# A change to a kernel

A Trainium2 kernel in Tile for eight cores. Each change is traced through the code before it is run; then its result is given, and at the end why.

## The inputs

From the reference program:

~~~python
kernel_name = 'mk_conv_seq_d1_conv_nhwc768_a81cee'
_drawn_inputs = setup_float32
def setup_float32(seed: int = 0):
    np.random.seed(seed)
    _w = jnp.asarray
    def _rec_inputs():
        import jax
        import jax.numpy as jnp
        _gk = jax.random.key(0)
        x = -4.65e-05 + 0.9999 * jax.random.normal(jax.random.fold_in(_gk, 1), (4, 128, 128, 768), jnp.float32)
        return x
    x = _rec_inputs()
    def _L0_conv_setup():
        import jax, jax.numpy as jnp
        import numpy as np
        B, H, W, C = (4, 128, 128, 768)
        NUM_BLOCKS = 8
        BLOCK = C // NUM_BLOCKS
        HSF = 1
        SCALE = 0.02
        LAMBD = 0.01
        HARD_FRAC = 1.0
        def softshrink(v, lambd):
            return jnp.where(v > lambd, v - lambd, jnp.where(v < -lambd, v + lambd, 0.0))
        key = jax.random.key(0)
        ks = jax.random.split(key, 5)
        return {'x': jax.random.normal(ks[0], (B, H, W, C), dtype=jnp.float32), 'w1': SCALE * jax.random.normal(ks[1], (2, NUM_BLOCKS, BLOCK, BLOCK * HSF), dtype=jnp.float32), 'b1': SCALE * jax.random.normal(ks[2], (2, NUM_BLOCKS, BLOCK * HSF), dtype=jnp.float32), 'w2': SCALE * jax.random.normal(ks[3], (2, NUM_BLOCKS, BLOCK * HSF, BLOCK), dtype=jnp.float32), 'b2': SCALE * jax.random.normal(ks[4], (2, NUM_BLOCKS, BLOCK), dtype=jnp.float32)}
    _L0_conv_all = _L0_conv_setup()
    _L0_conv_in = {k: v for k, v in _L0_conv_all.items() if k in ('w1', 'b1', 'w2', 'b2', )}
    del _L0_conv_all
    return {
        "x": x,
        "L0_conv_w1": _L0_conv_in["w1"],
        "L0_conv_b1": _L0_conv_in["b1"],
        "L0_conv_w2": _L0_conv_in["w2"],
        "L0_conv_b2": _L0_conv_in["b2"],
    }
def setup_float32(seed=0):
    import zlib
    import numpy as np
    out = dict(_drawn_inputs(seed))
    spreads = {}
    factors = {'L0_conv_b1': 8.0}
    for name, (base, spread) in spreads.items():
        noise = np.random.default_rng([zlib.crc32(name.encode()), seed]).standard_normal(out[name].shape)
        drawn = base * np.exp(spread * noise) if base else spread * noise
        out[name] = jnp.asarray(drawn.astype(out[name].dtype))
    for name, factor in factors.items():
        out[name] = (out[name] * factor).astype(out[name].dtype)
    return out
def setup_inputs():
    return {k: jnp.asarray(v).astype(jnp.bfloat16) for k, v in setup_float32(0).items()}
~~~

## The kernel

This version passes the check below.

~~~python
from contextlib import ExitStack
import ml_dtypes
import numpy as np
from concourse import mybir
from concourse.libnrt import PhysicalAddress, logical_to_physical_core_id
from concourse.kernels.custom_comms.operand import get_peer_info
BF = mybir.dt.bfloat16
F32 = mybir.dt.float32
ALU = mybir.AluOpType
AF = mybir.ActivationFunctionType
NARM = 128
NODE = 128
LAM = 0.01
B, H, W, C, BLK = 4, 128, 128, 768, 96
CH = 4
NCH = H // CH
NB = 6
LAG = 3
KG = 4
def input_shard_spec():
    eight = ("core_a", "core_b", "hbm")
    return {
        "x": (None, None, None, eight),
        "L0_conv_w1": (None, eight, None, None),
        "L0_conv_b1": (None, eight, None),
        "L0_conv_w2": (None, eight, None, None),
        "L0_conv_b2": (None, eight, None),
    }
def _core(arm, r):
    base = arm.logical - arm.logical % 8
    return PhysicalAddress.from_phys(logical_to_physical_core_id((base + r) % NODE, arm.node_id_4, trn_type="TRN2"))
def _mask(arm, r):
    return get_peer_info(_core(arm, r), _core(arm, 0)).peer_dma_mask
def _tables():
    n = np.arange(128)
    s = 1.0 / np.sqrt(128.0)
    k65 = np.arange(65)
    k63 = np.arange(1, 64)
    ang = lambda a, b: 2 * np.pi * np.outer(a, b) / 128.0
    fa = np.concatenate([np.cos(ang(n, k65)), -np.sin(ang(n, k63))], 1) * s
    c63, s63 = np.cos(ang(n, k63)), np.sin(ang(n, k63))
    c0, c64 = np.ones((128, 1)), np.cos(ang(n, np.array([64])))
    fbr = np.concatenate([c63, c0, -s63, c64], 1) * s
    fbi = np.concatenate([s63, c0, c63, -c64], 1) * s
    kh = np.concatenate([k63, [0], 128 - k63, [64]])
    cc = np.cos(ang(kh, n)) * s
    cs = -np.sin(ang(kh, n)) * s
    alpha = np.full(65, 2.0)
    alpha[0] = alpha[64] = 1.0
    wd = np.concatenate([alpha[:, None] * np.cos(ang(k65, n)), -2.0 * np.sin(ang(k63, n))], 0) * s
    return [t.astype(ml_dtypes.bfloat16) for t in (fa, fbr, fbi, cc, cs, wd, np.eye(128))]
class Unit:
    def __init__(self, tc, x, consts, pools, split):
        self.tc, self.nc, self.x = tc, tc.nc, x
        self.k = consts
        self.p = pools
        self.split = split
        self.turn = 0
        self.pend = []
    def load_later(self, b, gate=False):
        nc = self.nc
        xt = self.p["x"][b % len(self.p["x"])]
        if gate:
            nc.scalar.copy(xt[:, 0, 0:1], self.k["zero"][:, 0:1])
        nc.sync.dma_start(out=xt[:], in_=self.x[b].rearrange("h w c -> w h c"))
        return xt
    def warm(self, n):
        pw = self.bank([128, 2, 512], "pw")
        for i in range(n):
            self.nc.tensor.matmul(pw[:, i % 2, :], self.k["zero"][:, 0:128], self.k["zero"][:], start=True, stop=True)
    def fill(self, n):
        pw = self.p["pv"].tile([128, 512], F32, name="pw", tag="pv")
        for i in range(n):
            self.nc.tensor.matmul(pw[:], self.k["zero"][:, 0:128], self.k["zero"][:], start=True, stop=True)
    def bank(self, shape, name):
        return self.p["pb"].tile(shape, F32, name=name, tag="pb")
    def evac(self, i, out, in_, split=False):
        if (self.split or split) and i % 2:
            self.nc.vector.tensor_copy(out, in_)
        else:
            self.nc.scalar.copy(out, in_)
    def banks(self, i, name):
        p = self.p
        if i % 2 == 0:
            return [(p["pb"].tile([128, 8, 128], F32, name=name, tag="pb"), 0, 8, i // 2)]
        return [(p[t].tile([128, 4, 128], F32, name=name, tag=t), 4 * e, 4, e) for e, t in enumerate(("po", "pv"))]
    def fwd(self, g, k0, n, a):
        nc, k, p = self.nc, self.k, self.p
        pb = p["pb"].tile([128, KG, 2, 128], F32, name="pb", tag="pb")
        for j in range(n):
            kw = k0 + j
            nc.tensor.matmul(pb[0:96, j, 0, :], a[:, kw, :], k["fbr"][:], start=True, stop=True)
            im = a[:, 64 + kw, :] if 0 < kw < 64 else k["zero"][:, 0:96]
            nc.tensor.matmul(pb[0:96, j, 1, :], im, k["fbi"][:], start=True, stop=True)
        xg = k["xg"][g % len(k["xg"])]
        xb = p["xb"].tile([96, KG, 2, 128], BF, name="xb")
        nc.scalar.copy(xb[:, 0:n], pb[0:96, 0:n])
        nc.vector.tensor_copy(xg[0:96, 0:n, :, 63:128:64], xb[:, 0:n, :, 63:128:64])
        ins = [xb[:, 0:n, t].rearrange("p n (a s) -> p n a s", a=2)[:, :, :, 0:63] for t in range(2)]
        for half, op in ((0, ALU.add), (64, ALU.subtract)):
            nc.vector.tensor_tensor(xg[0:96, 0:n, :, half:half + 63], ins[0], ins[1], op)
        return xg
    def aside(self):
        if self.pend:
            self.pend.pop(0)()
    def mlp1(self, g, n, xg):
        nc, k, p = self.nc, self.k, self.p
        og = k["og"][g % len(k["og"])]
        for t, (wa, wp, wm) in enumerate((("wr0", "wi1n", "wr1"), ("wr1", "wr0", "wr0n"))):
            po = p["po"].tile([128, KG, 128], F32, name="po", tag="po")
            nc.tensor.matmul(po[0:96, 0:n], k[wa][:], xg[:, 0:n, 0, :], start=True, stop=False)
            nc.tensor.matmul(po[0:96, 0:n, 0:64], k[wp][0:96], xg[0:96, 0:n, 1, 0:64], start=False, stop=False)
            nc.tensor.matmul(po[0:96, 0:n, 64:128], k[wm][0:96], xg[0:96, 0:n, 1, 64:128], start=False, stop=True)
            nc.scalar.activation(og[0:96, t, 0:n], po[0:96, 0:n], AF.Relu)
        return og
    def mlp2(self, n, og, v):
        nc, k, p = self.nc, self.k, self.p
        for j0 in range(0, n, 2):
            m = min(2, n - j0)
            pv = p["pv"].tile([128, 2, 192], F32, name="pv", tag="pv")
            for j in range(m):
                nc.tensor.matmul(pv[:, j], og[:, 0, j0 + j, :], k["m2r"][:], start=True, stop=False)
                nc.tensor.matmul(pv[:, j], og[0:96, 1, j0 + j, :], k["m2i"][0:96], start=False, stop=True)
            self.evac(j0 // 2, v[:, j0:j0 + m].rearrange("p n r c -> p n (r c)"), pv[:, 0:m])
    def shrink(self, k0, n, v):
        nc = self.nc
        s = self.p["s"]
        t = self.p["t"].tile([128, 2 * KG, 2, BLK], BF, name="t")
        lo, hi = max(k0, 1), min(k0 + n, 64)
        ops = [lambda: nc.vector.tensor_scalar(t[:, 0:n], v[:, 0:n], -LAM, LAM, ALU.max, ALU.min)]
        for q in range(2):
            ops.append(lambda q=q: nc.vector.tensor_tensor(s[q][:, k0:k0 + n, :], v[:, 0:n, q], t[:, 0:n, q], ALU.subtract))
        if hi > lo:
            ops += [
                lambda: nc.vector.tensor_copy(s[0][:, 64 + lo:64 + hi, :], s[1][:, lo:hi, :]),
                lambda: nc.vector.tensor_scalar(s[1][:, 64 + lo:64 + hi, :], s[0][:, lo:hi, :], -1.0, None, ALU.mult),
            ]
        self.pend += ops
    def widths(self, j, xt, first):
        a = self.p["s"][0]
        parts = self.banks(j, "pa") if first else [(self.bank([128, 8, 128], "pa"), 0, 8, 0)]
        for pa, d, m, e in parts:
            c0 = 8 * j + d
            for i in range(m):
                self.nc.tensor.matmul(pa[:, i, :], xt[:, :, c0 + i], self.k["fa"][:], start=True, stop=True)
            self.evac(e, a[:, :, c0:c0 + m], pa[:].rearrange("p c s -> p s c"))
        if first and j == 5:
            self.warm(18)
    def modes(self):
        a = self.p["s"][0]
        groups = [(k0, KG) for k0 in range(0, 64, KG)] + [(64, 1)]
        ng = len(groups)
        f, o, v, start = {}, {}, None, 0
        for i in range(ng + 3):
            if 0 <= i - 2 < ng:
                o[i - 2] = self.mlp1(i - 2, groups[i - 2][1], f[i - 2])
            g = i - 3
            if g >= 0:
                k0, n = groups[g]
                if v is None:
                    v, start = self.p["v"].tile([128, 2 * KG, 2, BLK], BF, name="v"), k0
                d = k0 - start
                self.mlp2(n, o[g], v[:, d:d + n])
                if d or g >= ng - 3:
                    self.shrink(start, d + n, v)
                    v = None
            if i < ng:
                f[i] = self.fwd(i, *groups[i], a)
                for _ in range(2 + i % 2):
                    self.aside()
            else:
                while self.pend:
                    self.aside()
            yield i
        self.warm(9)
    def heights(self, j):
        nc, k = self.nc, self.k
        s, z = self.p["s"], self.p["s"][1]
        for pc, d, m, e in self.banks(j, "pc"):
            c0 = 8 * j + d
            for i in range(m):
                nc.tensor.matmul(pc[:, i, :], s[0][:, :, c0 + i], k["cc"][:], start=True, stop=False)
                nc.tensor.matmul(pc[:, i, :], s[1][:, :, c0 + i], k["cs"][:], start=False, stop=True)
            self.evac(e, z[:, :, c0:c0 + m], pc[:].rearrange("p c h -> p h c"))
    def spatial(self, xt, j, last):
        nc, k = self.nc, self.k
        z = self.p["s"][1]
        for pd, d, m, e in self.banks(j if last else 1, "pd"):
            pd = pd[:].rearrange("p (a q) s -> p a (q s)", q=4)[:, :, 0:384]
            h0 = 8 * j + d
            xv = xt[:, h0:h0 + m, :].rearrange("p (a h) c -> p a (h c)", h=4)
            act = e % 2 == 0 if last else j in (6, 13, 15)
            for i in range(m // 4):
                nc.tensor.matmul(pd[:, i], k["wd"][:], z[:, h0 + 4 * i:h0 + 4 * i + 4, :], start=True, stop=not act)
            if act:
                for i in range(m // 4):
                    nc.tensor.matmul(pd[:, i], k["eye"][:], xv[:, i], start=False, stop=True)
                nc.scalar.copy(xv, pd)
            else:
                nc.vector.tensor_tensor(xv, pd, xv, ALU.add)
    def run(self, rows, early):
        xts = self.p["x"]
        for b in range(B):
            done = 0
            def step():
                nonlocal done
                if b and done < H // 8:
                    self.spatial(xts[b - 1], done, False)
                    done += 1
                    rows(b - 1, 8 * done)
            for j in range(BLK // 8):
                self.widths(j, xts[b], b == 0)
                if j:
                    step()
            step()
            step()
            step()
            if b == 0:
                self.k["derive"]()
                self.warm(3)
            for i in self.modes():
                if i < 2:
                    step()
                    if b == 0:
                        self.fill(3)
                if b == 0 and i == 4:
                    early()
            for j in range(BLK // 8):
                self.heights(j)
        for j in range(H // 8):
            self.spatial(xts[B - 1], j, True)
            rows(B - 1, 8 * j + 8)
def _body_562f5b4a6fd3_kernel(tc, ins, outs):
    nc = tc.nc
    x, out = ins["x"], outs[0]
    w1, b1, w2, b2 = (ins["L0_conv_" + s] for s in ("w1", "b1", "w2", "b2"))
    pid = nc.partition_id()
    n_arr = CH * (3 * 16 + 4 * 8)
    with tc.sbuf_pool(name="const", bufs=1) as cp:
        k = {}
        xts = [cp.tile([128, H, BLK], BF, name=f"x{i}") for i in range(B)]
        ss = cp.tile([128, 2, 128, BLK], BF, name="ss")
        k["zero"] = cp.tile([128, 512], BF, name="zero")
        nc.vector.memset(k["zero"][:], 0.0)
        nc.scalar.activation(k["zero"][:, 0:1], k["zero"][:, 0:1], AF.Relu)
        names = ("fa", "fbr", "fbi", "cc", "cs", "wd", "eye")
        drams = [nc.inline_tensor(tab, name="tab_" + name) for name, tab in zip(names, _tables())]
        for name in names:
            k[name] = cp.tile([128, 128], BF, name=name)
        nc.sync.dma_start(out=k["fa"][:], in_=drams[0][:, :])
        for c0 in range(0, BLK, 48):
            nc.sync.dma_start(out=xts[0][:, :, c0:c0 + 48], in_=x[0, :, :, c0:c0 + 48].rearrange("h w c -> w h c"))
        for name, dram in list(zip(names, drams))[1:3]:
            nc.gpsimd.dma_start(out=k[name][:], in_=dram[:, :])
        for name, j in (("wr0", 0), ("wr1", 1)):
            k[name] = cp.tile([97, 96], BF, name=name)
            nc.gpsimd.dma_start(out=k[name][0:96, :], in_=w1[j, 0])
            nc.gpsimd.dma_start(out=k[name][96:97, :], in_=b1[j])
        k["m2r"] = cp.tile([97, 192], BF, name="m2r")
        k["m2i"] = cp.tile([97, 192], BF, name="m2i")
        for j in range(2):
            nc.gpsimd.dma_start(out=k["m2r"][0:96, 96 * j:96 * j + 96], in_=w2[j, 0])
            nc.gpsimd.dma_start(out=k["m2r"][96:97, 96 * j:96 * j + 96], in_=b2[j])
        for name, dram in list(zip(names, drams))[3:]:
            nc.gpsimd.dma_start(out=k[name][:], in_=dram[:, :])
        k["xg"], k["og"] = [], []
        for i in range(3):
            xg = cp.tile([97, KG, 2, 128], BF, name=f"xg{i}")
            nc.vector.memset(xg[96:97], 1.0)
            k["xg"].append(xg)
        for i in range(2):
            og = cp.tile([97, 2, KG, 128], BF, name=f"og{i}")
            nc.vector.memset(og[96:97], 1.0)
            k["og"].append(og)
        for name in ("wi1n", "wr0n"):
            k[name] = cp.tile([97, 96], BF, name=name)
        def derive():
            nc.vector.tensor_scalar(k["wi1n"][0:96, :], k["wr1"][0:96, :], -1.0, None, ALU.mult)
            nc.vector.tensor_scalar(k["wr0n"][0:96, :], k["wr0"][0:96, :], -1.0, None, ALU.mult)
            nc.vector.tensor_scalar(k["m2i"][0:96, 0:96], k["m2r"][0:96, 96:192], -1.0, None, ALU.mult)
            nc.vector.tensor_copy(k["m2i"][0:96, 96:192], k["m2r"][0:96, 0:96])
        k["derive"] = derive
        land = [cp.tile([128, CH, C], BF, name=f"land{i}") for i in range(NB)]
        with tc.collective(replica_groups=[list(range(8))], shared_outs=[l[:] for l in land], sems=2 * NB) as cc:
            arr, cred = cc.sems[:NB], cc.sems[NB:]
            def pools(stack):
                return {
                    "x": xts,
                    "ss": ss,
                    "s": [ss[:, 0], ss[:, 1]],
                    "xb": stack.enter_context(tc.sbuf_pool(name="xb", bufs=2)),
                    "t": stack.enter_context(tc.sbuf_pool(name="t", bufs=1)),
                    "v": stack.enter_context(tc.sbuf_pool(name="v", bufs=2)),
                    "pb": stack.enter_context(tc.psum_pool(name="pb", bufs=2)),
                    "po": stack.enter_context(tc.psum_pool(name="po", bufs=2)),
                    "pv": stack.enter_context(tc.psum_pool(name="pv", bufs=2)),
                }
            with tc.If(pid == 0) as cmp:
                with ExitStack() as st:
                    p = pools(st)
                    u = Unit(tc, x, k, p, True)
                    u.warm(30)
                    cc.wait_entry_barrier(synchronizes=[l[:] for l in land])
                    total = B * NCH
                    nxt = 0
                    def rows(b, h):
                        nonlocal nxt
                        while nxt < (b * H + h) // CH:
                            n, slot = nxt, land[nxt % NB]
                            h0 = (n % NCH) * CH
                            cc.wait_inc(arr[n % NB], n_arr, acquire=[slot[:]], block_collective=True)
                            nc.gpsimd.tensor_copy(slot[:, :, 0:BLK], xts[b][:, h0:h0 + CH, :])
                            nc.sync.dma_start(out=out[b, h0:h0 + CH].rearrange("h w c -> w h c"), in_=slot[:])
                            old = n - LAG
                            if old >= 0 and old + NB < total:
                                cc.remote_sem_update_broadcast(cred[old % NB], release=[land[old % NB][:]])
                                cc.wait_inc(cred[old % NB], 2, block_collective=True)
                            nxt += 1
                    u.run(rows, lambda: [u.load_later(b, b == 1) for b in range(1, B)])
            with cmp.Else():
                with ExitStack() as st:
                    p = pools(st)
                    u = Unit(tc, x, k, p, True)
                    u.warm(30)
                    nxt = 0
                    def rows(b, h):
                        nonlocal nxt
                        while nxt < (b * H + h) // CH:
                            n, h0 = nxt, (nxt % NCH) * CH
                            slot = land[n % NB]
                            if n >= NB:
                                cc.wait_inc(cred[n % NB], 2, acquire=[slot[:]], block_collective=True)
                            for arm in tc.SwitchCoreId([mybir.EngineType.Pool], n=NARM):
                                r = arm.logical % 8
                                if r == 0:
                                    continue
                                pa = _core(arm, 0)
                                for q in range(CH):
                                    cc.remote_dma(slot[:, q, r * BLK:(r + 1) * BLK], xts[b][:, h0 + q, :],
                                                  remote_sem=arr[n % NB], pid=pa.pnc, routing_id=pa.rid,
                                                  dma_engine_mask=_mask(arm, r))
                            nxt += 1
                    u.run(rows, lambda: [u.load_later(b, b == 1) for b in range(1, B)])
def kernel(tc, ins, outs):
    with tc.manual_schedule():
        _body_562f5b4a6fd3_kernel(tc, ins, outs)
~~~

## The check

Each version is built for the chip and then run in the instruction-level simulator with its race detector on. The run must end, and the outputs must be finite and agree with the reference within bounds. A version can fail by a data race, a semaphore race, a deadlock, NaN or inf, wrong values, a read of memory that it has not written, or a refusal by the build. The simulator fills memory that was never written with NaN and refuses most reads of bytes that still belong to an earlier tile. Tile gives a tile its slot at its first write; tiles of one tag take their slots in the order in which the code first writes them, while other ready work may be reordered; a deadlock over slots is found when the kernel is built.

## Change 1, to the kernel above

~~~diff
--- before.py
+++ after.py
@@ -57,6 +57,7 @@
         self.split = split
         self.turn = 0
         self.pend = []
+        self.late = []
     def load_later(self, b, gate=False):
         nc = self.nc
         xt = self.p["x"][b % len(self.p["x"])]
@@ -113,7 +114,7 @@
             nc.tensor.matmul(po[0:96, 0:n, 64:128], k[wm][0:96], xg[0:96, 0:n, 1, 64:128], start=False, stop=True)
             nc.scalar.activation(og[0:96, t, 0:n], po[0:96, 0:n], AF.Relu)
         return og
-    def mlp2(self, n, og, v):
+    def mlp2(self, n, og, v, tail):
         nc, k, p = self.nc, self.k, self.p
         for j0 in range(0, n, 2):
             m = min(2, n - j0)
@@ -121,8 +122,8 @@
             for j in range(m):
                 nc.tensor.matmul(pv[:, j], og[:, 0, j0 + j, :], k["m2r"][:], start=True, stop=False)
                 nc.tensor.matmul(pv[:, j], og[0:96, 1, j0 + j, :], k["m2i"][0:96], start=False, stop=True)
-            self.evac(j0 // 2, v[:, j0:j0 + m].rearrange("p n r c -> p n (r c)"), pv[:, 0:m])
-    def shrink(self, k0, n, v):
+            self.evac(0 if tail else j0 // 2, v[:, j0:j0 + m].rearrange("p n r c -> p n (r c)"), pv[:, 0:m])
+    def shrink(self, k0, n, v, tail):
         nc = self.nc
         s = self.p["s"]
         t = self.p["t"].tile([128, 2 * KG, 2, BLK], BF, name="t")
@@ -130,7 +131,12 @@
         ops = [lambda: nc.vector.tensor_scalar(t[:, 0:n], v[:, 0:n], -LAM, LAM, ALU.max, ALU.min)]
         for q in range(2):
             ops.append(lambda q=q: nc.vector.tensor_tensor(s[q][:, k0:k0 + n, :], v[:, 0:n, q], t[:, 0:n, q], ALU.subtract))
-        if hi > lo:
+        if tail and hi > lo:
+            self.late += [
+                lambda: nc.scalar.copy(s[0][:, 64 + lo:64 + hi, :], s[1][:, lo:hi, :]),
+                lambda: nc.scalar.mul(s[1][:, 64 + lo:64 + hi, :], s[0][:, lo:hi, :], -1.0),
+            ]
+        elif hi > lo:
             ops += [
                 lambda: nc.vector.tensor_copy(s[0][:, 64 + lo:64 + hi, :], s[1][:, lo:hi, :]),
                 lambda: nc.vector.tensor_scalar(s[1][:, 64 + lo:64 + hi, :], s[0][:, lo:hi, :], -1.0, None, ALU.mult),
@@ -144,14 +150,15 @@
             for i in range(m):
                 self.nc.tensor.matmul(pa[:, i, :], xt[:, :, c0 + i], self.k["fa"][:], start=True, stop=True)
             self.evac(e, a[:, :, c0:c0 + m], pa[:].rearrange("p c s -> p s c"))
-        if first and j == 5:
-            self.warm(18)
+        if first and j == 7:
+            self.warm(7)
     def modes(self):
         a = self.p["s"][0]
         groups = [(k0, KG) for k0 in range(0, 64, KG)] + [(64, 1)]
         ng = len(groups)
         f, o, v, start = {}, {}, None, 0
         for i in range(ng + 3):
+            ready, self.late = self.late, []
             if 0 <= i - 2 < ng:
                 o[i - 2] = self.mlp1(i - 2, groups[i - 2][1], f[i - 2])
             g = i - 3
@@ -160,9 +167,9 @@
                 if v is None:
                     v, start = self.p["v"].tile([128, 2 * KG, 2, BLK], BF, name="v"), k0
                 d = k0 - start
-                self.mlp2(n, o[g], v[:, d:d + n])
+                self.mlp2(n, o[g], v[:, d:d + n], g >= ng - 4)
                 if d or g >= ng - 3:
-                    self.shrink(start, d + n, v)
+                    self.shrink(start, d + n, v, g >= ng - 3)
                     v = None
             if i < ng:
                 f[i] = self.fwd(i, *groups[i], a)
@@ -171,7 +178,10 @@
             else:
                 while self.pend:
                     self.aside()
+                for op in ready:
+                    op()
             yield i
+        assert not self.late and not self.pend
         self.warm(9)
     def heights(self, j):
         nc, k = self.nc, self.k
@@ -181,6 +191,7 @@
             for i in range(m):
                 nc.tensor.matmul(pc[:, i, :], s[0][:, :, c0 + i], k["cc"][:], start=True, stop=False)
                 nc.tensor.matmul(pc[:, i, :], s[1][:, :, c0 + i], k["cs"][:], start=False, stop=True)
+            e = {10: 0, 11: 1 - e}.get(j, e)
             self.evac(e, z[:, :, c0:c0 + m], pc[:].rearrange("p c h -> p h c"))
     def spatial(self, xt, j, last):
         nc, k = self.nc, self.k
@@ -223,7 +234,7 @@
                     step()
                     if b == 0:
                         self.fill(3)
-                if b == 0 and i == 4:
+                if b == 0 and i == 0:
                     early()
             for j in range(BLK // 8):
                 self.heights(j)
@@ -248,8 +259,8 @@
         for name in names:
             k[name] = cp.tile([128, 128], BF, name=name)
         nc.sync.dma_start(out=k["fa"][:], in_=drams[0][:, :])
-        for c0 in range(0, BLK, 48):
-            nc.sync.dma_start(out=xts[0][:, :, c0:c0 + 48], in_=x[0, :, :, c0:c0 + 48].rearrange("h w c -> w h c"))
+        for c0, c1 in ((0, 64), (64, BLK)):
+            nc.sync.dma_start(out=xts[0][:, :, c0:c1], in_=x[0, :, :, c0:c1].rearrange("h w c -> w h c"))
         for name, dram in list(zip(names, drams))[1:3]:
             nc.gpsimd.dma_start(out=k[name][:], in_=dram[:, :])
         for name, j in (("wr0", 0), ("wr1", 1)):
@@ -299,7 +310,7 @@
                 with ExitStack() as st:
                     p = pools(st)
                     u = Unit(tc, x, k, p, True)
-                    u.warm(30)
+                    u.warm(41)
                     cc.wait_entry_barrier(synchronizes=[l[:] for l in land])
                     total = B * NCH
                     nxt = 0
@@ -308,8 +319,8 @@
                         while nxt < (b * H + h) // CH:
                             n, slot = nxt, land[nxt % NB]
                             h0 = (n % NCH) * CH
-                            cc.wait_inc(arr[n % NB], n_arr, acquire=[slot[:]], block_collective=True)
                             nc.gpsimd.tensor_copy(slot[:, :, 0:BLK], xts[b][:, h0:h0 + CH, :])
+                            cc.wait_inc(arr[n % NB], n_arr if n else n_arr // CH * (CH + 1), acquire=[slot[:, :, BLK:]], block_collective=True)
                             nc.sync.dma_start(out=out[b, h0:h0 + CH].rearrange("h w c -> w h c"), in_=slot[:])
                             old = n - LAG
                             if old >= 0 and old + NB < total:
@@ -321,7 +332,7 @@
                 with ExitStack() as st:
                     p = pools(st)
                     u = Unit(tc, x, k, p, True)
-                    u.warm(30)
+                    u.warm(41)
                     nxt = 0
                     def rows(b, h):
                         nonlocal nxt
@@ -340,7 +351,18 @@
                                                   remote_sem=arr[n % NB], pid=pa.pnc, routing_id=pa.rid,
                                                   dma_engine_mask=_mask(arm, r))
                             nxt += 1
-                    u.run(rows, lambda: [u.load_later(b, b == 1) for b in range(1, B)])
+                    def first():
+                        for b in range(1, B):
+                            u.load_later(b, b == 1)
+                        for arm in tc.SwitchCoreId([mybir.EngineType.Pool], n=NARM):
+                            r = arm.logical % 8
+                            if r == 0:
+                                continue
+                            pa = _core(arm, 0)
+                            cc.remote_dma(land[0][:, 0, r * BLK:(r + 1) * BLK], xts[0][:, 0, :],
+                                          remote_sem=arr[0], pid=pa.pnc, routing_id=pa.rid,
+                                          dma_engine_mask=_mask(arm, r))
+                    u.run(rows, first)
 def kernel(tc, ins, outs):
     with tc.manual_schedule():
         _body_562f5b4a6fd3_kernel(tc, ins, outs)
~~~

### Trace

1. The hunks, in diff order.
   - `self.late = []`: a new host-side list.
   - `mlp2(..., tail)`: with tail set, every `pv` evacuation uses index 0, so ScalarE.
   - `shrink(..., tail)`: the two mirror writes into `s[0]`/`s[1]` rows `64+lo:64+hi` go to `late` as ScalarE copy and mul.
   - `widths`: `warm(18)` after j=5 becomes `warm(7)` after j=7, tag `pb`.
   - `modes`: `ready` swapped at trip start and run in the drain trips; tail flags; an assert.
   - `heights`: evacuation engine altered for j=10 and 11.
   - `early()` at i=0 instead of 4.
   - First x load split 64/32 instead of 48/48.
   - `warm(41)` in both branches.
   - Core 0: the own-column copy moves before `wait_inc`; acquire narrowed to columns 96 up; count for n=0 changed.
   - Peers: `first()` adds one remote DMA into `land[0]` row 0, raising `arr[0]`.

2. Tail trips in `modes`. There are 16 groups of 4 plus (64,1), so ng=17 and i runs 0..19. `shrink` gets tail for g>=14, that is i=17, 18, 19, all in the `else` arm. Could a `ready` list be dropped by the `i < ng` arm? `late` is first filled at i=17, after the last such trip (i=16), so none is lost. At i=17 `ready` is empty and the late pair of g=14 is stored. At i=18 it is taken out, run after the drain, and g=15's pair stored. At i=19 g=15's pair runs; g=16 has lo=64, hi=min(65,64)=64, so nothing is added. The assert sees two empty lists.

3. Do the late ops read finished data? The g=14 pair reads `s[1][:, 56:60]` and `s[0][:, 56:60]`, written by the two subtractions in `pend`, drained by `while self.pend` at i=17. The pair runs at i=18. For g=15, rows 60:64 are written at i=18 and read at i=19. Writer is VectorE and reader ScalarE, an ordinary tile dependency that Tile waits for. The closures capture lo, hi, s of their own call.

4. Could the late write to `s[0]` rows 120..127 destroy inputs? `s[0]` is also `a`, read by `fwd` as `a[:, 64 + kw, :]`. The last `fwd` is i=16; the late ops are emitted at i=18 and 19, with the WAR tracked. Rows 64+56..64+63 = 120..127 are complete before `heights` starts. ScalarE with bf16 SBUF operands and a constant multiply is legal, and negation is exact.

5. Slots of `v` and `t`. `v` has two slots; g=14, 15, 16 each take one. The slot for g=16 is needed at i=19, and the readers of g=14's `v` were emitted at i=17. Late ops read only `s`, so they do not lengthen `v` or `t` lifetimes. `t` has one slot, and `pend` is FIFO, so the previous `t` is fully read before the next first write. No slot cycle results.

6. `mlp2` with tail covers g>=13: `evac(0, ...)` sends both `pv` tiles to ScalarE, reading PSUM as it did for even indices. Same values, one reader per bank.

7. `heights`: j=10 comes from `banks` as one part with e=5, now 0, hence ScalarE. j=11 yields two parts with e=0 and 1, now 1 and 0. The dict is built anew each pass and `e` is not used later in the body. Columns and tags are unchanged: `po` and `pv` are separate tiles and so separate banks. The Trainium skill lets ScalarE and VectorE read PSUM together when the bank differs.

8. `warm(7)` at j=7 takes a `pb` tile of [128,2,512] fp32, 4 KiB, two banks, as before; it writes zeros that nobody reads. `warm(41)` does likewise. Its only operand, `zero`, is filled before the branch.

9. The load split: 0:64 and 64:96 cover all 96 columns. `widths` j=7 reads columns 56..63, j=8 reads 64..71, each inside one written piece. The gate copy and loads of x1..x3 at i=0 touch buffers first read at b=1.

10. Core 0 order. n=0: Pool copies into `land[0][:, :, 0:96]`, then waits. Peers write only columns r*96 with r>=1, so bytes are disjoint from the copy. n=6: the copy needs slot 0 free of the output DMA of n=0. That DMA is a local reader of `slot[:]`, so Tile makes the copy wait. The credit for old=0 is sent at n=3 with `release=[land[0][:]]`, before peers may rewrite it. The output DMA still follows both the copy (columns 0:96) and the acquire (96:768). The narrowing leaves no remote column unacquired.

11. Count. n_arr = 4*(48+32) = 320, so a row from all seven peers gives 80. For n=0 the wait is 320//4*5 = 400: four real rows plus the early one, with the same [128,96] shape and the same mask. Could n=6 traffic on `arr[0]` meet it instead? Peers wait for `cred[0]` before n=6, and core 0 sends that after its n=0 wait. So 400 requires every early and every real increment, and later n use 320 with nothing left over.

12. The early DMA's source. `xts[0][:, 0, :]` is read at b=0, i=0, after the load, which Tile orders. At b=1 `spatial(xts[0], 0)` overwrites row 0 in place. Is that ordered after the read? The passing code never rewrote a remotely sent buffer, so this WAR is new. Both are tile accesses in the same program, and Tile records DMA reads and waits on their completion before a later write.

13. Its destination. The early DMA and the real q=0 DMA write the same bytes of core 0's `land[0]`. The Trainium skill's DMA page says two DMAs on one engine are not ordered, so issue order is not enough. Which wait separates them? The real DMA reads row 0 after `spatial` wrote it, and `spatial` waits for the early DMA's completion by step 12. The skill states that completion means the data has landed, so early write, completion, `spatial`, then real DMA form a chain. The internals of `remote_dma`'s local completion are not printed; this is the one residual uncertainty. Raw x in row 0 is therefore overwritten before the 400 is reached.

14. Can the early write reach core 0 before it is ready? `land` is allocated before the collective, and core 0's only local writer of it is the copy into columns 0:96, after `wait_entry_barrier`. The early DMA is traced after the whole of `widths`; its placement relative to the collective's entry is the same kind as the original first sends. No added wait points from core 0 to a peer, so no cycle forms.

15. Weighing. The arithmetic of tails, counts and columns closes. The riskiest new access is the early remote write to `land[0]` row 0, closed by the in-place `nc.vector.tensor_tensor(xv, pd, xv, ALU.add)` that must wait for the early DMA before the real one may read. If that completion were untracked, a data race would be the first failure. The forecast is a pass.

Verdict before the run: it passes the check (chance of passing: 75 in 100).

### Result

The version failed with a data race.

~~~text
concourse.bass_interp.WorkerRaceCondition: Worker process crashed during simulation: 1 (exit code 1)
Worker 1 raised bass_rust.RaceCondition: Multi-core race on land0_154: prior op issued by core 2, current op issued by core 2 (detected on core 0)
WRITE(land0_154) without proper synchronization with prior op WRITE(land0_154) that updates collective_0_88 to 16, but this WRITE only waited on collective_0_88 >= 0.
Prior Instruction I-5633 :  PL RemoteDMAHostgenTriggerAnt out=[dt.bfloat16@land0_154_set+192:[[3072, 128], [1, 96]]] in=[dt.bfloat16@x0_106_set:[[12288, 128], [1, 96]]] local_sem_update=SyncUpdate(sync_type='semaphore', id=135, ant_name='DMAHOSTGEN1_88', update_mode='sem-add-imm', update_value=16, update_reg=None) dma_engine_masks=[65535] alu_ops=[0] n_srcs=[1] n_dsts=[1] dst_core_ids=[4] dst_routing_ids=[0] dst_write_sems=[101] dst_write_sem_names=['collective_0_88'] src_core_ids=[256] src_read_sems=[256] src_read_sem_names=['']  layer=timed_kernel
Current Instruction I-6681 :  PL RemoteDMAHostgenTriggerAnt wait:S[monotonic_255]>=R[Pool_monotonic_255_cnt] out=[dt.bfloat16@land0_154_set+192:[[3072, 128], [1, 96]]] in=[dt.bfloat16@x0_106_set:[[12288, 128], [1, 96]]] local_sem_update=SyncUpdate(sync_type='semaphore', id=136, ant_name='DMAHOSTGEN2_88', update_mode='sem-add-imm', update_value=16, update_reg=None) dma_engine_masks=[65535] alu_ops=[0] n_srcs=[1] n_dsts=[1] dst_core_ids=[4] dst_routing_ids=[0] dst_write_sems=[101] dst_write_sem_names=['collective_0_88'] src_core_ids=[256] src_read_sems=[256] src_read_sem_names=['']  layer=timed_ [cut]
Prior Instruction Traceback:
File "kernel.py", line 368, in kernel
_body_562f5b4a6fd3_kernel(tc, ins, outs)
File "kernel.py", line 365, in _body_562f5b4a6fd3_kernel
u.run(rows, first)
File "kernel.py", line 238, in run
early()
File "kernel.py", line 362, in first
cc.remote_dma(land[0][:, 0, r * BLK:(r + 1) * BLK], xts[0][:, 0, :],
~~~

## Trying a fix

Core 2 writes the same bytes of core 0's `land[0]` twice: offset 192, its columns 192:288 of row 0. I-5633 is the early send in `first()`, which raises `collective_0_88` (`arr[0]`) to 16. I-6681, whose line is cut, is likely the real `q` = 0 send at `n` = 0. It waited only for `collective_0_88` >= 0, since the peers' `wait_inc` on `cred` is skipped below `NB`. The chain of step 13 offers only the sender's local completion; no wait on core 0's arrival count lies between the writes. The added `cc.remote_dma(land[0]...` set this off. A repair must let core 0 count the early 80 and then grant the slot. A credit reuses the kernel's own hand-back, keeps the early send and needs no extra SBUF.

~~~diff
--- before.py
+++ after.py
@@ -321,5 +321,5 @@
                             h0 = (n % NCH) * CH
                             nc.gpsimd.tensor_copy(slot[:, :, 0:BLK], xts[b][:, h0:h0 + CH, :])
-                            cc.wait_inc(arr[n % NB], n_arr if n else n_arr // CH * (CH + 1), acquire=[slot[:, :, BLK:]], block_collective=True)
+                            cc.wait_inc(arr[n % NB], n_arr, acquire=[slot[:, :, BLK:]], block_collective=True)
                             nc.sync.dma_start(out=out[b, h0:h0 + CH].rearrange("h w c -> w h c"), in_=slot[:])
                             old = n - LAG
@@ -328,5 +328,11 @@
                                 cc.wait_inc(cred[old % NB], 2, block_collective=True)
                             nxt += 1
-                    u.run(rows, lambda: [u.load_later(b, b == 1) for b in range(1, B)])
+                    def grant():
+                        for b in range(1, B):
+                            u.load_later(b, b == 1)
+                        cc.wait_inc(arr[0], n_arr // CH, acquire=[land[0][:]], block_collective=True)
+                        cc.remote_sem_update_broadcast(cred[0], release=[land[0][:]])
+                        cc.wait_inc(cred[0], 2, block_collective=True)
+                    u.run(rows, grant)
             with cmp.Else():
                 with ExitStack() as st:
@@ -340,5 +346,5 @@
                             n, h0 = nxt, (nxt % NCH) * CH
                             slot = land[n % NB]
-                            if n >= NB:
+                            if n == 0 or n >= NB:
                                 cc.wait_inc(cred[n % NB], 2, acquire=[slot[:]], block_collective=True)
                             for arm in tc.SwitchCoreId([mybir.EngineType.Pool], n=NARM):
~~~

Each early write now raises `arr[0]`, core 0 waits for all 80, signals `cred[0]`, and every peer waits for 2 before its real sends at `n` = 0. The counts split as 80 and then 320, and the next `cred[0]` signal follows all real arrivals, so it cannot race with the first wait. The new risks are a release with no local access of `land[0]` before it, and a hidden fault in the hoisted copy. A pass is likelier. Chance of passing: 80 in 100.

The patched version passed the check.

The run confirms that ordering the early and real sends through `arr[0]` and a `cred[0]` credit closes the race; nothing was run on a chip. It removes the reported race and keeps the early send. Two statements above go too far: the early writes raised `arr[0]` in the failing version too, and the new part is that core 0 waits for their 80 by itself; and a credit is not the only possible repair, since leaving out the early send would also remove the pair (not tried). It gives up the peers' free start at `n` = 0: each waits until all seven early writes have arrived, though it rewrites its own columns alone, and core 0's Pool waits at `i` = 0. That wait and signal could also stand at the head of core 0's `rows`; this was not tried.

## Why change 1 failed

The deciding rule comes from the message: a remote write by a second send instruction to the same bytes must be ordered after the first one's increment of the destination semaphore. The sender's local completion raises another semaphore and was not credited for this. Before the change, slot 0 was first rewritten at n=6, behind the wait on `cred[0]`, which core 0 signals after its own wait on `arr[0]`.

On a chip the in-place add on row 0 stands between the two sends and likely waits for the early one's local completion (not run).

The trace in hindsight. Step 13 went wrong. It found the exact pair and asked "Which wait separates them?", then answered "early write, completion, `spatial`, then real DMA form a chain". It assumed that completion seen on the sender orders two remote writes for the detector.

The printed code showed the gap: the sole `arr` wait was core 0's, and nothing core 0 did after it reached a peer before n=0. In the patched version core 0 waits for the early 80 alone and signals the peers, and they wait for that signal before their sends at n=0.

Step 15 repeats the error by making the race depend on an untracked local completion. Step 11's numbers held for the failing version: 80 per row, 320, and 400 for n=0. The patched version takes the same 400 as 80 and then 320. Step 10's credit timing also holds.

To carry over. When an added remote send writes bytes of a peer's buffer that a later send writes too, look for a wait on the first send's `remote_sem` that the second send is ordered after, for instance the receiver's wait followed by its signal back to the sender; a sender-side chain through the source buffer did not satisfy the detector here.
